# A change to a kernel

A Trainium2 kernel in Tile. Each change is traced through the code before it is run; then its result is given, and at the end why.

## The inputs

From the reference program:

~~~python
kernel_name = 'mk_prb_d1_jaxref_r2_d10c29'
_drawn_inputs = setup_inputs
def setup_inputs(seed: int=0):
    np.random.seed(seed)
    _w = jnp.asarray
    def _L0_attn_setup():
        import jax, jax.numpy as jnp
        import numpy as np
        B, S, D, H = (4, 1024, 512, 16)
        HD = D // H
        key = jax.random.key(seed)
        ks = jax.random.split(key, 5)
        s = 1.0 / np.sqrt(D)
        return {'x': jax.random.normal(ks[0], (B, S, D), dtype=jnp.float32), 'W_attn': jax.random.normal(ks[1], (D, 3 * D), dtype=jnp.float32) * s, 'b_attn': jnp.zeros((3 * D,), dtype=jnp.float32), 'W_proj': jax.random.normal(ks[2], (D, D), dtype=jnp.float32) * s, 'b_proj': jnp.zeros((D,), dtype=jnp.float32)}
    _L0_attn_in = _L0_attn_setup()
    def _L0_ffn_setup():
        import jax, jax.numpy as jnp
        import numpy as np
        BLOCK = 16
        _GRID = jnp.array([0.0, 0.5, 1.0, 1.5, 2.0, 3.0, 4.0, 6.0], dtype=jnp.float32)
        _MID = jnp.array([0.25, 0.75, 1.25, 1.75, 2.5, 3.5, 5.0], dtype=jnp.float32)
        def fp4_quant_dequant(x):
            shape = x.shape
            xb = x.reshape(shape[:-1] + (shape[-1] // BLOCK, BLOCK))
            scale = jnp.max(jnp.abs(xb), axis=-1, keepdims=True) / 6.0
            scale = jnp.maximum(scale, jnp.float32(1e-12))
            xn = xb / scale
            idx = jnp.searchsorted(_MID, jnp.abs(xn))
            q = _GRID[idx] * jnp.sign(xn) * scale
            return q.reshape(shape)
        def fp4_linear(x, w):
            xq = fp4_quant_dequant(x)
            wq = fp4_quant_dequant(w)
            return jnp.einsum('bsk,nk->bsn', xq, wq)
        key = jax.random.key(seed)
        k1, k2, k3, k4 = jax.random.split(key, 4)
        H, I = (512, 1408)
        x = jax.random.normal(k1, (4, 2048, H), dtype=jnp.float32)
        w_gate = jax.random.normal(k2, (I, H), dtype=jnp.float32) * 0.02
        w_up = jax.random.normal(k3, (I, H), dtype=jnp.float32) * 0.02
        w_down = jax.random.normal(k4, (H, I), dtype=jnp.float32) * 0.02
        return {'x': x, 'w_gate': w_gate, 'w_up': w_up, 'w_down': w_down}
    _L0_ffn_in = _L0_ffn_setup()
    _d = {'L0_attn_x': _L0_attn_in['x'], 'L0_attn_W_attn': _L0_attn_in['W_attn'], 'L0_attn_b_attn': _L0_attn_in['b_attn'], 'L0_attn_W_proj': _L0_attn_in['W_proj'], 'L0_attn_b_proj': _L0_attn_in['b_proj'], 'L0_ffn_w_gate': _L0_ffn_in['w_gate'], 'L0_ffn_w_up': _L0_ffn_in['w_up'], 'L0_ffn_w_down': _L0_ffn_in['w_down']}
    _x0 = _d['L0_attn_x']
    _d['L0_attn_x'] = jax.random.normal(jax.random.fold_in(jax.random.key(seed), 1), (8, 1024, 512), dtype=_x0.dtype)
    del _x0
    return _d
def setup_inputs(seed=0):
    import zlib
    import numpy as np
    out = dict(_drawn_inputs(seed))
    spreads = {'L0_attn_b_attn': (0.0, 0.1), 'L0_attn_b_proj': (0.0, 0.1)}
    factors = {}
    for name, (base, spread) in spreads.items():
        noise = np.random.default_rng([zlib.crc32(name.encode()), seed]).standard_normal(out[name].shape)
        drawn = base * np.exp(spread * noise) if base else spread * noise
        out[name] = jnp.asarray(drawn.astype(out[name].dtype))
    for name, factor in factors.items():
        out[name] = (out[name] * factor).astype(out[name].dtype)
    return out
~~~

## The kernel

This version passes the check below. Parts that the changes do not touch are left out, as marked.

~~~python
import itertools
from contextlib import ExitStack
import concourse.bass as bass
import concourse.tile as tile
from concourse import mybir
from concourse.masks import make_causal_mask, make_identity
from concourse._compat import with_exitstack
F32 = mybir.dt.float32
F32R = mybir.dt.float32r
BF16 = mybir.dt.bfloat16
I32 = mybir.dt.int32
AF = mybir.ActivationFunctionType
ALU = mybir.AluOpType
AX = mybir.AxisListType
PSUM = bass.MemoryType.PSUM
DRAM = bass.MemoryType.DRAM
P = 128
HEADS = 16
BLOCK = 16
# ... lines 20 to 34 left out
):
    nc = tc.nc
    B, S, D = x.shape
    I = w_gate.shape[0]
    HD = D // HEADS
    NC = D // P
    NI = I // P
    NT = S // P
    QT = 2
    QW = QT * P
    HPC = P // HD
    HU = 2
    NU = HEADS // HU
    assert NU == NT
    QG = 4
# ... lines 50 to 55 stand in the diff
    const = ctx.enter_context(tc.tile_pool(name="const", bufs=1))
    p1 = ctx.enter_context(tc.tile_pool(name="p1", bufs=1))
    p2 = ctx.enter_context(tc.tile_pool(name="p2", bufs=2))
    p3 = ctx.enter_context(tc.tile_pool(name="p3", bufs=3))
    p4 = ctx.enter_context(tc.tile_pool(name="p4", bufs=4))
# ... lines 61 to 67 stand in the diff
    mask = const.tile([P, P], F32, name="mask")
    make_causal_mask(nc, mask, mask_val=MASKED)
    power = const.tile([P, 1], F32, name="power")
    nc.gpsimd.memset(power, -0.5)
    pick_f = p1.tile([P, HPC, P], F32, name="full")
# ... lines 73 to 79 left out
    zeros = p1.tile([P, W], F32, name="high")
# ... lines 81 to 87 left out
    bv = const.tile([P, NC], F32, name="bv")
    bp = const.tile([P, D], F32, name="bp")
    wgT = const.tile([P, NC, I], F32, name="wgT")
    wuT = const.tile([P, NC, I], F32, name="wuT")
    wdT = const.tile([P, NI, D], F32, name="wdT")
# ... lines 93 to 99 stand in the diff
            waiting_list.append(self)
        def now(self):
            if self.action is not None:
# ... lines 103 to 112 stand in the diff
            self.cols = itertools.cycle(range(0, src.shape[2], 2 * P))
            self.loaded = []
        def load(self):
            if self.count is not None:
                self.count -= 1
                if self.count < 0:
                    return
            col = next(self.cols)
            w = self.pool.tile([P, NC, 2 * P], F32, name=self.name)
            nc.sync.dma_start(out=w, in_=self.src[:, :, col : col + 2 * P])
            self.loaded.append(w)
        def take(self):
            return self.loaded.pop(0)
    ring_a = Ring(p2, "wa", wa_in, B * NT // QT * 3 * D // (2 * P))
    ring_p = Ring(p1, "wp", wp_in)
    def load_biases():
        nc.sync.dma_start(out=bv, in_=b_attn[2 * D : 3 * D].rearrange("(c p) -> p c", p=P))
        nc.sync.dma_start(out=bp, in_=b_proj.partition_broadcast(P))
        wide = p1.tile([P, NC, P], F32, name="xqT")
# ... lines 132 to 169 stand in the diff
            rows, cols = src.shape
            for r in range(0, rows, P):
                for c in range(0, cols, CW):
                    pieces.append((src, dst, r, c, min(CW, cols - c)))
        def load(src, dst, r, c, w):
# ... lines 175 to 193 stand in the diff
    def normed(tl):
        xt = tl.xt
        stats = p4.tile([P, 6], F32, name="stats")
        mv = p4.tile([P, 2], F32, name="mv")
        rstd = p4.tile([P, 1], F32, name="rstd")
        nc.vector.bn_stats(stats, xt)
# ... lines 200 to 249 stand in the diff
                            pq[:, j, :],
                            lhsT=wa[:, c, j * P : (j + 1) * P],
                            rhs=xnT[:, c, :],
                            start=(c == 0),
                            stop=(c == NC - 1),
# ... lines 255 to 257 left out
                full = p1.tile([P, 2, QW], F32, name="full")
                for j in range(2):
                    nc.scalar.activation(
                        full[:, j, :],
                        pq[:, j, :],
                        AF.Identity,
# ... lines 264 to 284 stand in the diff
                        pv[:, i, :],
                        lhsT=xnT[:, c, i * P : (i + 1) * P],
                        rhs=wa[:, c, :],
                        start=(c == 0),
                        stop=(c == NC - 1),
                    )
            ring_a.load()
# ... lines 292 to 303 stand in the diff
            tl = p5.tile([P, HU, W], F32R, name=name)
            for g, piece in enumerate(pieces):
                nc.sync.dma_start(
                    out=tl.bitcast(F32)[g * HD : (g + 1) * HD],
                    in_=un.batch.qk[s, piece, f, r0 * HD : (r0 + HU) * HD, h * W : (h + 1) * W].rearrange(
# ... lines 309 to 314 left out
            v = p4.tile([P, QG, HU * HD], F32, name="vs")
# ... lines 316 to 320 left out
    def maxima(un):
        NK = QG * HU
        neg = p2.tile([P, 3, NK], F32, name="neg")
        for t in range(NT):
            Q, i = t // QG, t % QG
            for r in range(HU):
# ... lines 327 to 333 stand in the diff
                        rhs=un.ks[h][:, r, :n],
                        start=True,
                        stop=True,
# ... lines 337 to 344 stand in the diff
        by_head = lambda a: a.rearrange("p (i r) -> p r i", r=HU)
        nc.vector.tensor_copy(high, neg[:, :2, :])
# ... lines 347 to 359 stand in the diff
            Later(2.5, load)
        def load():
            un.shT = shifts[un.n % 2]
            for q in range(2):
# ... lines 364 to 372 stand in the diff
            waiting = []
            sums = [p1.tile([P, W], F32, name=f"sum{r}") for r in range(HU)]
            def summed(group):
                for r in range(HU):
# ... lines 377 to 387 stand in the diff
                    nc.tensor.matmul(
                        y[row : row + HD, q0:],
                        lhsT=un.vs[h][:, jj, r * HD : (r + 1) * HD],
                        rhs=pr[:, q0:],
                        start=(j < 2),
                        stop=(j >= last - 1),
# ... lines 394 to 407 stand in the diff
                    nc.tensor.matmul(
                        w[:, q0:],
                        lhsT=un.ks[h][:, r, jj * P : (jj + 1) * P],
                        rhs=un.qs[Q][:, r, q0:],
                        start=False,
                        stop=True,
# ... lines 414 to 419 stand in the diff
                            in_=pr[:, q0 : q0 + P],
                            compare_op=ALU.is_ge,
                            fill=0.0,
                            base=0,
# ... lines 424 to 442 stand in the diff
                    nc.tensor.matmul(
                        z[row : row + HD, :],
                        lhsT=ones,
                        rhs=sums[r][:, half * W // 2 : (half + 1) * W // 2],
                        start=True,
                        stop=True,
# ... lines 449 to 459 stand in the diff
                    nc.sync.dma_start(
                        out=un.batch.y[part, f, rows, Q * W : (Q + 1) * W],
                        in_=yu[part * HU * HD : (part + 1) * HU * HD, :],
                    )
                for g in range(2 * HU):
# ... lines 465 to 525 stand in the diff
                    Later(4.0, lambda following=following: load(following))
                for i0, w in chunks:
                    yield Job(tl, i0, w)
        stream = jobs()
        older = []
        while True:
            pair = [job for job in (next(stream, None), next(stream, None)) if job is not None]
            if not pair and not older:
# ... lines 534 to 546 stand in the diff
                if not pair:
# ... lines 548 to 554 stand in the diff
    def finish(tl):
        t = tl.t
        def load_part():
            tl.stored.now()
            part = p3.tile([P, D], F32, name="res")
            nc.sync.dma_start(out=part, in_=tl.part)
            return part
        cols = slice(t * P, (t + 1) * P)
        parts = []
        for part in range(2):
            yT = p1.tile([P, NC, P], F32, name=f"yT{part}")
            nc.sync.dma_start(out=yT, in_=tl.batch.y[part, :, :, cols].rearrange("f p t -> p f t"))
            parts.append(yT)
        yT, more = parts
        inv = p1.tile([P, NC, P], F32, name="inv_y")
        heads = tl.batch.inverses.rearrange("(f u) q r t -> q u r f t", u=HPC // HU)
        for r in range(HPC):
            nc.sync.dma_start(
# ... lines 573 to 584 stand in the diff
                nc.tensor.matmul(po, lhsT=yT[:, c, :], rhs=wp[:, c, :], start=(c == 0), stop=(c == NC - 1))
# ... lines 586 to 595 stand in the diff
            self.v = dram.tile([NT, P, D], F32, name="v_kept")
            self.y = dram.tile([2, NC, P, S], F32, name="y_kept")
            self.sums = dram.tile([NU, 2, 2 * HU, W // 2], F32, name="sums_kept")
            self.inverses = dram.tile([NU, 2, HU, W], F32, name="inv_kept")
    class Job:
        def __init__(self, tl, i0, w):
            self.tl, self.i0, self.w = tl, i0, w
# ... lines 603 to 637 stand in the diff
    def begin(n):
        tl = tiles[n]
        if tl.t == 0:
            batches.append(Batch())
# ... lines 642 to 648 stand in the diff
        nc.sync.dma_start(out=bqk, in_=b_attn[0 : 2 * D].rearrange("(s c p) -> p s c", p=P, c=NC))
# ... lines 650 to 658 stand in the diff
        for un in units:
            un.batch = None
        for n in range(3):
            units[n].batch = batches[0]
        ring_p.load()
        for n, h in ((0, 0), (0, 1), (1, 0)):
# ... lines 665 to 675 stand in the diff
            if n == N - AHEAD + 1:
                for half in range(2):
                    wp = p2.tile([P, NC, 2 * P], F32, name="wa")
                    nc.sync.dma_start(out=wp, in_=wp_in[:, :, half * 2 * P : (half + 1) * 2 * P])
                    resident.append(wp)
            streams = []
# ... lines 682 to 685 left out
            def loads(n=n):
                if n + 1 < N:
                    load_half(units[n + 1], 1)
                if n + 2 < N:
                    load_half(units[n + 2], 0)
                if n + 1 < N:
# ... lines 692 to 701 stand in the diff
                part = (PIECES - EARLY) / LAG * 0.5
                streams.append((up_to(weights_steps, part, late), part))
# ... lines 704 to 718 stand in the diff
_INS = [
# ... lines 720 to 729 left out
def kernel(**inputs):
# ... lines 731 to 737 left out
    for name in _INS:
        a = _np.ascontiguousarray(inputs[name])
        arrays[f"in_{name}_dram"] = a
        args.append(nc.dram_tensor(f"in_{name}_dram", a.shape, _mybir.dt.from_np(a.dtype), kind="ExternalInput").ap())
    for i, (shape, dtype) in enumerate(_OUTS):
        dt = _mybir.dt.from_np(_np.dtype(dtype))
        args.append(nc.dram_tensor(f"out_{i}_dram", shape, dt, kind="ExternalOutput").ap())
# ... lines 745 to 749 left out
~~~

## The check

Each version is built for the chip and then run in the instruction-level simulator with its race detector on. The run must end, and the outputs must be finite and agree with the reference within bounds. A version can fail by a data race, a semaphore race, a deadlock, NaN or inf, wrong values, a read of memory that it has not written, or a refusal by the build. The simulator fills memory that was never written with NaN and refuses most reads of bytes that still belong to an earlier tile. Tile gives a tile its slot at its first write; tiles of one tag take their slots in the order in which the code first writes them, while other ready work may be reordered; a deadlock over slots is found when the kernel is built.

## Change 1, to the kernel above

~~~diff
--- before.py
+++ after.py
@@ -50,6 +50,10 @@
     W = QG * P
     AHEAD = 10
     LAG = 8
+    SPREAD = 1.4
+    HOP = 0.15
+    TABLE = 1.3
+    AHEAD_OF_OTHERS = 0.3
     SCALE = HD**-0.5
     CW = 4 * P
     chunks = [(c, min(CW, I - c)) for c in range(0, I, CW)]
@@ -61,7 +65,7 @@
     p5 = ctx.enter_context(tc.tile_pool(name="p5", bufs=5))
     p8 = ctx.enter_context(tc.tile_pool(name="p8", bufs=8))
     dram = ctx.enter_context(tc.tile_pool(name="dram", bufs=4, space=DRAM))
-    ps_g = ctx.enter_context(tc.tile_pool(name="ps_g", bufs=6, space=PSUM))
+    ps_g = ctx.enter_context(tc.tile_pool(name="ps_g", bufs=1, space=PSUM))
     ps_a = ctx.enter_context(tc.tile_pool(name="ps_a", bufs=1, space=PSUM))
     ident = const.tile([P, P], F32, name="ident")
     make_identity(nc, ident)
@@ -93,7 +97,22 @@
     wa_in = w_attn.rearrange("(c p) f -> p c f", p=P)
     wp_in = w_proj.rearrange("(c p) f -> p c f", p=P)
     clock = [0.0]
+    free = {"act": 0.0, "dve": 0.0, "pool": 0.0}
+    table = [None]
     waiting_list = []
+    def on(engine, us, after=0.0):
+        free[engine] = max(free[engine], clock[0], after + HOP) + us
+        return free[engine]
+    def act(columns, after=0.0, function="other"):
+        if function == "other":
+            function = table[0]
+        switch = TABLE if function != table[0] else 0.0
+        table[0] = function
+        return on("act", 0.1 + 0.00095 * columns + switch, after)
+    def dve(us, after=0.0):
+        return on("dve", us, after)
+    def pool(us, after=0.0):
+        return on("pool", us, after)
     class Later:
         def __init__(self, us, action):
             self.due, self.action = clock[0] + us, action
@@ -103,10 +122,29 @@
                 action, self.action = self.action, None
                 action()
     def passed(us):
-        clock[0] += us
-        for entry in [e for e in waiting_list if e.due <= clock[0]]:
-            waiting_list.remove(entry)
-            entry.now()
+        end = clock[0] + us
+        while True:
+            due = [e for e in waiting_list if e.due <= end]
+            if not due:
+                break
+            first = min(due, key=lambda e: e.due)
+            waiting_list.remove(first)
+            clock[0] = max(clock[0], first.due)
+            first.now()
+        clock[0] = end
+    class Banks:
+        def __init__(self):
+            self.tiles = [ps_g.tile([P, W], F32, name=f"bank{k}") for k in range(6)]
+            self.at = [0.0] * 6
+        def when(self, count):
+            return sorted(self.at)[count - 1] if count else 0.0
+        def take(self):
+            k = self.at.index(min(self.at))
+            self.at[k] = float("inf")
+            return k, self.tiles[k]
+        def back(self, k, time):
+            self.at[k] = time
+    banks = Banks()
     class Ring:
         def __init__(self, pool, name, src, count=None):
             self.pool, self.name, self.src, self.count = pool, name, src, count
@@ -132,38 +170,81 @@
         nc.vector.tensor_copy(wide, bv.unsqueeze(2).broadcast_to([P, NC, P]))
         for half in range(2):
             wp = ring_p.take()
-            pb = ps_g.tile([P, 2 * P], F32, name="g")
+            k, bank = banks.take()
+            pb = bank[:, : 2 * P]
             for c in range(NC):
                 nc.tensor.matmul(pb, lhsT=wide[:, c, :], rhs=wp[:, c, :], start=(c == 0), stop=(c == NC - 1))
             cols = slice(half * 2 * P, (half + 1) * 2 * P)
             nc.vector.tensor_tensor(bp[:, cols], pb, bp[:, cols], ALU.add)
             ring_p.load()
-    def quantised(src, w, xs, spreader=None):
-        nb = w // BLOCK
-        blocks = lambda a: a.rearrange("p (n e) -> p n e", e=BLOCK)
-        spread = lambda a: a.unsqueeze(2).broadcast_to([P, nb, BLOCK])
-        scale = p4.tile([P, CW // BLOCK], F32, name="scale")[:, :nb]
-        inv = p4.tile([P, CW // BLOCK], F32, name="inv")[:, :nb]
-        nc.vector.tensor_reduce(scale, blocks(src), AX.X, ALU.max, apply_absolute_value=True)
-        nc.vector.tensor_scalar(scale, scale, 1.0 / 6.0, 1e-12, ALU.mult, ALU.max)
-        nc.vector.reciprocal(inv, scale)
-        nc.vector.tensor_scalar_mul(inv, inv, 1.0 - 2.0**-24)
-        step = p1.tile([P, CW], F32, name="step")[:, :w]
-        spreader = spreader or nc.vector
-        spreader.tensor_tensor(blocks(xs), blocks(src), spread(inv), ALU.mult)
-        nc.vector.tensor_scalar(
-            step.bitcast(I32), xs.bitcast(I32), 0x7F800000, None, ALU.bitwise_and
-        )
-        nc.vector.tensor_scalar(step, step, 1.0, 1.5 * 2.0**22, ALU.max, ALU.mult)
-        nc.vector.tensor_tensor(xs, xs, step, ALU.add)
-        nc.vector.tensor_tensor(xs, xs, step, ALU.subtract)
-        spreader.tensor_tensor(blocks(xs), blocks(xs), spread(scale), ALU.mult)
-        return xs
-    def transposed(dst, src, n, engine):
-        pt = ps_g.tile([P, 512], F32, name="g")
+            passed(1.8)
+            banks.back(k, dve(0.4))
+    running = []
+    class Quantised:
+        def __init__(self, src, w, xs, after=0.0, helper=False):
+            while len(running) > 1:
+                running[0].done()
+            running.append(self)
+            self.out, self.end = xs, 0.0
+            self.left = []
+            start = max(0.0, after - clock[0])
+            for wide, us, engine, action in self.operations(src, w, xs, helper):
+                us = us + wide * w / CW
+                self.left.append(Later(start, lambda us=us, engine=engine, action=action: self.one(us, engine, action)))
+                start += SPREAD * us
+            self.expected = clock[0] + start
+        def one(self, us, engine, action):
+            action()
+            self.end = on(engine, us, self.end)
+        def ready(self):
+            return self.expected if any(e.action for e in self.left) else self.end
+        def done(self):
+            for entry in self.left:
+                entry.now()
+            if self in running:
+                running.remove(self)
+            return self.out
+        def operations(self, src, w, xs, helper):
+            nb = w // BLOCK
+            blocks = lambda a: a.rearrange("p (n e) -> p n e", e=BLOCK)
+            spread = lambda a: a.unsqueeze(2).broadcast_to([P, nb, BLOCK])
+            scale = p4.tile([P, CW // BLOCK], F32, name="scale")[:, :nb]
+            inv = p4.tile([P, CW // BLOCK], F32, name="inv")[:, :nb]
+            step = p2.tile([P, CW], F32, name="step")[:, :w]
+            spreader, name, cost = (nc.gpsimd, "pool", 1.1) if helper else (nc.vector, "dve", 0.68)
+            def scales():
+                nc.vector.tensor_scalar(scale, scale, 1.0 / 6.0, 1e-12, ALU.mult, ALU.max)
+                nc.vector.reciprocal(inv, scale)
+                nc.vector.tensor_scalar_mul(inv, inv, 1.0 - 2.0**-24)
+            def powers():
+                nc.vector.tensor_scalar(
+                    step.bitcast(I32), xs.bitcast(I32), 0x7F800000, None, ALU.bitwise_and
+                )
+                nc.vector.tensor_scalar(step, step, 1.0, 1.5 * 2.0**22, ALU.max, ALU.mult)
+            return [
+                (
+                    0.65,
+                    0.0,
+                    "dve",
+                    lambda: nc.vector.tensor_reduce(
+                        scale, blocks(src), AX.X, ALU.max, apply_absolute_value=True
+                    ),
+                ),
+                (0.15, 0.55, "dve", scales),
+                (cost, 0.0, name, lambda: spreader.tensor_tensor(blocks(xs), blocks(src), spread(inv), ALU.mult)),
+                (0.9, 0.0, "dve", powers),
+                (0.67, 0.0, "dve", lambda: nc.vector.tensor_tensor(xs, xs, step, ALU.add)),
+                (0.67, 0.0, "dve", lambda: nc.vector.tensor_tensor(xs, xs, step, ALU.subtract)),
+                (cost, 0.0, name, lambda: spreader.tensor_tensor(blocks(xs), blocks(xs), spread(scale), ALU.mult)),
+            ]
+    def transposed(dst, src, n):
+        k, bank = banks.take()
         for i in range(n):
-            nc.tensor.transpose(pt[:, i * P : (i + 1) * P], src[:, i * P : (i + 1) * P], ident)
-        engine(dst, pt[:, : n * P].rearrange("p (n e) -> p n e", e=P))
+            nc.tensor.transpose(bank[:, i * P : (i + 1) * P], src[:, i * P : (i + 1) * P], ident)
+        nc.scalar.copy(dst, bank[:, : n * P].rearrange("p (n e) -> p n e", e=P))
+        end = act(n * P, clock[0] + 0.11 * n)
+        banks.back(k, end)
+        return end
     def weights_quantised():
         pieces = []
         for src, dst in ((w_gate, wgT), (w_up, wuT), (w_down, wdT)):
@@ -175,19 +256,19 @@
             raw = p3.tile([P, CW], F32, name="hid")[:, :w]
             nc.sync.dma_start(out=raw, in_=src[r : r + P, c : c + w])
             return raw
-        loaded = [load(*piece) for piece in pieces[:2]]
+        loaded = [load(*piece) for piece in pieces[:3]]
         done = []
+        yield 0.0, clock[0] + 4.0, 0
         for k, piece in enumerate(pieces):
-            if k + 2 < len(pieces):
-                loaded.append(load(*pieces[k + 2]))
             raw = loaded.pop(0)
-            done.append((piece, quantised(raw, piece[4], raw, nc.gpsimd)))
-            yield 0.0
-            if k > 0 or k == len(pieces) - 1:
-                for (_, dst, r, c, w), wq in done[: 2 if k == len(pieces) - 1 else 1]:
-                    transposed(dst[:, c // P : (c + w) // P, r : r + P], wq, w // P, nc.scalar.copy)
-                done.pop(0)
-            yield 0.5
+            done.append((piece, Quantised(raw, piece[4], raw, helper=k < EARLY)))
+            while len(done) > (1 if k + 1 < len(pieces) else 0):
+                (_, dst, r, c, w), wq = done.pop(0)
+                yield 0.0, wq.ready(), 1
+                transposed(dst[:, c // P : (c + w) // P, r : r + P], wq.done(), w // P)
+                if len(pieces) > k + 2:
+                    loaded.append(load(*pieces[k + 2]))
+                yield 0.11 * w / P, 0.0, 0, 0.5
     def load_tokens(tl):
         tl.xt = p2.tile([P, D], F32, name="xt")
         nc.sync.dma_start(out=tl.xt, in_=x[tl.b, tl.t * P : (tl.t + 1) * P, :])
@@ -200,50 +281,55 @@
         nc.vector.bn_aggr(mv, stats)
         nc.vector.tensor_scalar_add(rstd, mv[:, 1:2], EPS)
         nc.gpsimd.tensor_tensor(rstd, rstd, power, ALU.pow)
+        yield 0.0, pool(0.6, dve(1.05)), 0
         nc.vector.tensor_scalar(xt, xt, mv[:, 0:1], rstd, ALU.subtract, ALU.mult)
+        tl.ready = dve(0.6)
         if tl.n >= NT:
-            tl.xs = quantised(xt, D, p1.tile([P, CW], F32, name="xs"))
+            tl.xs = Quantised(xt, D, p1.tile([P, CW], F32, name="xs"))
     def prepare(tl):
         i = tl.t % QT
         if i == 0:
             tl.batch.xnT = p1.tile([P, NC, QW], F32, name="xnT")
-        transposed(tl.batch.xnT[:, :, i * P : (i + 1) * P], tl.xt, NC, nc.scalar.copy)
-        yield 0.5
+        yield 0.0, tl.ready, 1
+        end = transposed(tl.batch.xnT[:, :, i * P : (i + 1) * P], tl.xt, NC)
+        yield 0.45, 0.0, 0
         if tl.n >= NT:
             yield from keep_quantised(tl, tl.xs)
         if tl.n + 2 < N:
             load_tokens(tiles[tl.n + 2])
         if tl.n + 1 < N:
-            normed(tiles[tl.n + 1])
+            yield from normed(tiles[tl.n + 1])
         if i == QT - 1:
-            yield from project(tl.batch, tl.t // QT)
+            yield from project(tl.batch, tl.t // QT, end)
     def prepare_late(tl):
         xt = p3.tile([P, D], F32, name="res")
         nc.sync.dma_start(out=xt, in_=x[tl.b, tl.t * P : (tl.t + 1) * P, :])
         tl.xt = xt
-        yield 0.5
-        normed(tl)
-        xq = quantised(tl.xt, D, tl.xt)
-        yield 2.0
+        yield 0.0, clock[0] + 4.0, 0
+        yield from normed(tl)
+        xq = Quantised(tl.xt, D, tl.xt, tl.ready)
         yield from keep_quantised(tl, xq)
     kept = []
     stored = []
     def settle(entries):
         while entries:
-            entries.pop().now()
+            entries.pop(0).now()
     def keep_quantised(tl, xq):
+        yield 0.0, xq.ready(), 1
         settle(kept)
         xqT = p1.tile([P, NC, P], F32, name="xqT")
-        transposed(xqT, xq, NC, nc.scalar.copy)
+        end = transposed(xqT, xq.done(), NC)
         tl.xq = dram.tile([P, NC, P], F32, name="xq_kept", bufs=AHEAD + LAG + 4)
-        kept.append(Later(2.0, lambda: nc.sync.dma_start(out=tl.xq, in_=xqT)))
-        yield 0.5
-    def project(batch, g):
+        kept.append(Later(end - clock[0] + 0.5, lambda: nc.sync.dma_start(out=tl.xq, in_=xqT)))
+        yield 0.45, 0.0, 0
+    def project(batch, g, after):
         xnT = batch.xnT
+        yield 0.0, after, 1
         for s in range(2):
             for f in range(0, NC, 2):
                 wa = ring_a.take()
-                pq = ps_g.tile([P, 2, QW], F32, name="g")
+                k, bank = banks.take()
+                pq = bank.rearrange("p (j t) -> p j t", j=2)
                 for j in range(2):
                     for c in range(NC):
                         nc.tensor.matmul(
@@ -264,21 +350,27 @@
                         bias=bqk[:, s, f + j : f + j + 1],
                         scale=SCALE if s == 0 else 1.0,
                     )
+                    end = act(QW, clock[0] + 1.7 * (j + 1))
+                banks.back(k, end)
                 high = p1.tile([P, 2, QW], F32R, name="high")
                 low = full.bitcast(F32R)
-                nc.vector.tensor_copy(high, full)
-                nc.vector.tensor_tensor(low, full, high.bitcast(F32), ALU.subtract)
+                def split(full=full, high=high, low=low):
+                    nc.vector.tensor_copy(high, full)
+                    nc.vector.tensor_tensor(low, full, high.bitcast(F32), ALU.subtract)
+                    dve(1.1)
                 def store(s=s, f=f, high=high, low=low):
                     for piece, part in ((0, high), (1, low)):
                         nc.sync.dma_start(
                             out=batch.qk[s, piece, f : f + 2, :, g * QW : (g + 1) * QW].rearrange("f p t -> p f t"),
                             in_=part.bitcast(F32),
                         )
-                stored.append(Later(4.0, store))
-                yield 3.4
+                stored.append(Later(end - clock[0] - 0.3, split))
+                stored.append(Later(end - clock[0] + 2.0, store))
+                yield 3.44, 0.0, 1
         for f in range(0, NC, 2):
             wa = ring_a.take()
-            pv = ps_g.tile([P, QT, 2 * P], F32, name="g")
+            k, bank = banks.take()
+            pv = bank.rearrange("p (i t) -> p i t", i=QT)
             for i in range(QT):
                 for c in range(NC):
                     nc.tensor.matmul(
@@ -292,12 +384,14 @@
             settle(stored)
             v_out = p1.tile([P, QT, 2 * P], F32, name="full")
             nc.scalar.copy(v_out, pv)
+            end = act(W, clock[0] + 3.44)
+            banks.back(k, end)
             def store(f=f, v_out=v_out):
                 nc.sync.dma_start(
                     out=batch.v[g * QT : (g + 1) * QT, :, f * P : (f + 2) * P].rearrange("t p e -> p t e"), in_=v_out
                 )
-            stored.append(Later(3.0, store))
-            yield 3.4
+            stored.append(Later(end - clock[0] + 0.5, store))
+            yield 3.44, 0.0, 1
     def load_half(un, h):
         f, r0 = un.u * HU // HPC, un.u * HU % HPC
         for name, s, pieces, lst in (("qs", 0, (0, 0, 1, 1), un.qs), ("ks", 1, (0, 1, 0, 1), un.ks)):
@@ -327,7 +421,9 @@
                 k = i * HU + r
                 for h in range(Q + 1):
                     n = W if h < Q else (i + 1) * P
-                    sc = ps_g.tile([P, W], F32, name="g")
+                    bank, sc = banks.take()
+                    cost = max(0.11, n * 0.000444)
+                    end = clock[0] + cost
                     nc.tensor.matmul(
                         sc[:, :n],
                         lhsT=un.qs[Q][:, r, i * P : (i + 1) * P],
@@ -337,8 +433,11 @@
                     )
                     if h == Q:
                         nc.vector.tensor_tensor(sc[:, n - P : n], sc[:, n - P : n], mask, ALU.add)
+                        end = dve(0.3, end)
                     nc.vector.tensor_reduce(neg[:, Q + h, k : k + 1], sc[:, :n], AX.X, ALU.max, negate=True)
-                    yield n * 0.00044
+                    end = dve(0.08 + 0.00105 * n, end)
+                    banks.back(bank, end)
+                    yield cost, 0.0, 1
         nc.vector.tensor_tensor(neg[:, 1, :], neg[:, 1, :], neg[:, 2, :], ALU.min)
         high = p2.tile([P, 2, NK], F32R, name="neg_high")
         stat = p2.tile([P, 2, 2, HU, QG], F32, name="stat")
@@ -347,13 +446,14 @@
         for q in range(2):
             nc.vector.tensor_copy(stat[:, 0, q], by_head(high.bitcast(F32)[:, q, :]))
             nc.vector.tensor_tensor(stat[:, 1, q], by_head(neg[:, q, :]), stat[:, 0, q], ALU.subtract)
-        yield 0.6
         rows = 2 * 2 * NK
-        pt = ps_g.tile([P, W], F32, name="g")
+        yield 0.0, dve(1.1), 1, 0.3
+        bank, pt = banks.take()
         nc.tensor.transpose(pt[:rows, :P], stat.rearrange("p e q r i -> p (e q r i)"), ident)
         statT = p2.tile([rows, P], F32, name="statT")
         nc.scalar.copy(statT, pt[:rows, :P])
-        yield 0.3
+        end = act(P, clock[0] + 0.15)
+        banks.back(bank, end)
         def store():
             un.shift = dram.tile([2, 2, HU, W], F32, name="shift_kept")
             nc.sync.dma_start(out=un.shift.rearrange("e q r (i p) -> (e q r i) p", p=P), in_=statT)
@@ -364,9 +464,13 @@
                 for r in range(HU):
                     row = (q * HU + r) * HD
                     nc.sync.dma_start(out=un.shT.bitcast(F32)[row : row + 2, :], in_=un.shift[:, q, r, :])
-        Later(2.0, store)
+            un.ready = clock[0] + 4.0
+        Later(end - clock[0] + 0.5, store)
+        yield 0.15, 0.0, 0, 0.3
     def weigh(un):
         f, r0 = un.u * HU // HPC, un.u * HU % HPC
+        emptied = 0.0
+        yield 0.0, un.ready, 2
         for Q in range(2):
             y = ps_a.tile([P, W], F32, name="y")
             last = (Q + 1) * QG - 1
@@ -377,11 +481,12 @@
                     prs = [(pr, q0) for _, s, pr, q0 in group if s == r]
                     if group[0][0] == 0:
                         nc.gpsimd.tensor_tensor(sums[r], prs[0][0], prs[1][0], ALU.add)
+                        pool(1.35)
                     else:
                         for pr, q0 in prs:
+                            pool(0.1 + (W - q0) * 0.0024)
                             nc.gpsimd.tensor_tensor(sums[r][:, q0:], sums[r][:, q0:], pr[:, q0:], ALU.add)
             def weighted():
-                spent = 0.35
                 for j, r, pr, q0 in waiting:
                     h, jj = j // QG, j % QG
                     row = (j % 2 * HU + r) * HD
@@ -394,14 +499,14 @@
                         skip_group_check=True,
                         tile_position=(0, row),
                     )
-                    spent += (W - q0) * 0.00044
-                return spent
+                return 0.3 + (W - min(q0 for _, _, _, q0 in waiting)) * 0.0017
+            ready = 0.0
             for j in range(last + 1):
                 h, jj = j // QG, j % QG
                 q0 = jj * P if h == Q else 0
                 fresh = []
                 for r in range(HU):
-                    w = ps_g.tile([P, W], F32, name="g")
+                    bank, w = banks.take()
                     nc.tensor.matmul(
                         w[:, q0:], lhsT=pick[:, Q * HU + r, :], rhs=un.shT[:, q0:], start=True, stop=False
                     )
@@ -414,6 +519,9 @@
                     )
                     pr = p8.tile([P, W], F32, name="pr")
                     nc.scalar.activation(pr[:, q0:], w[:, q0:], AF.Exp)
+                    cost = max(0.22, (W - q0) * 0.00089)
+                    end = act(W - q0, clock[0] + cost * (r + 1), "exp")
+                    banks.back(bank, end)
                     if h == Q:
                         nc.gpsimd.affine_select(
                             out=pr[:, q0 : q0 + P],
@@ -424,19 +532,26 @@
                             pattern=[[1, P]],
                             channel_multiplier=-1,
                         )
+                        end = pool(0.37, end)
                     if j == 1 and q0 > 0:
                         nc.gpsimd.memset(pr[:, :q0], 0.0)
+                        end = pool(0.2)
                     fresh.append((j, r, pr, 0 if j < 2 else q0))
-                yield (W - q0) * 0.00044 * 4
                 if j % 2 == 0 and waiting:
-                    yield weighted()
+                    yield 2 * cost, max(ready, emptied), 0
+                    yield weighted(), 0.0, 2
                     waiting = []
+                else:
+                    yield 2 * cost, 0.0, 2 if j < last else 0
                 waiting += fresh
+                ready = end
                 if j % 2 == 1:
                     summed(waiting)
-            yield 0.8
-            spent = weighted()
-            z = ps_g.tile([P, W // 2], F32, name="g")
+            added = free["pool"]
+            yield 0.0, max(ready, emptied), 0
+            yield weighted(), added, 1
+            bank, full_z = banks.take()
+            z = full_z[:, : W // 2]
             for r in range(HU):
                 for half in range(2):
                     row = (r * 2 + half) * HD
@@ -449,11 +564,13 @@
                         skip_group_check=True,
                         tile_position=(0, row),
                     )
-            yield spent + 0.45
-            yu = p2.tile([P, W], F32, name="yu")
+            yu = p1.tile([P, W], F32, name="yu")
             nc.scalar.copy(yu, y)
+            emptied = act(W)
             zs = p2.tile([P, W // 2], F32, name="zs")
             nc.scalar.copy(zs, z)
+            end = act(W // 2, clock[0] + 0.65)
+            banks.back(bank, end)
             def store(Q=Q, yu=yu, zs=zs):
                 rows = slice(r0 * HD, (r0 + HU) * HD)
                 for part in range(2):
@@ -465,61 +582,77 @@
                     nc.sync.dma_start(out=un.batch.sums[un.u, Q, g : g + 1, :], in_=zs[g * HD : g * HD + 1, :])
                 if Q == 1:
                     Later(8.0, invert)
-            Later(4.0, store)
-            yield 0.0
+            Later(end - clock[0] + 0.5, store)
+            yield 0.65, 0.0, 2
         def invert():
             flat = HU * S // P
             z = p2.tile([P, flat], F32, name="z")
             nc.sync.dma_start(out=z, in_=un.batch.sums[un.u].rearrange("q g (p e) -> (q g p) e", e=flat))
-            nc.vector.reciprocal(z, z)
             inverses = un.batch.inverses[un.u].rearrange("q r (p e) -> (q r p) e", e=flat)
-            Later(12.0, lambda: nc.sync.dma_start(out=inverses, in_=z))
+            Later(5.0, lambda: nc.vector.reciprocal(z, z))
+            Later(8.0, lambda: nc.sync.dma_start(out=inverses, in_=z))
     def load(tl):
         tl.xqT = p3.tile([P, NC, P], F32, name="xqT_in")
         nc.sync.dma_start(out=tl.xqT, in_=tl.xq)
+        tl.there = clock[0] + 4.0
     def network(tiles):
+        emptied = [0.0]
         def turn(job):
+            yield 0.0, job.hq.ready(), 1
             job.hqT = p2.tile([P, CW // P, P], F32, name="hqT")
-            transposed(job.hqT[:, : job.w // P, :], job.hq, job.w // P, nc.scalar.copy)
-            yield 0.5
+            job.turned = transposed(job.hqT[:, : job.w // P, :], job.hq.done(), job.w // P)
+            yield 0.11 * job.w / P, 0.0, 0
         def down(job):
             tl = job.tl
+            yield 0.0, max(job.turned, emptied[0] if job.i0 == 0 else 0.0), 0
             if job.i0 == 0:
                 tl.acc = ps_a.tile([P, D], F32, name="acc")
                 tl.xr = p3.tile([P, D], F32, name="res")
                 nc.sync.dma_start(out=tl.xr, in_=x[tl.b, tl.t * P : (tl.t + 1) * P, :])
-                nc.gpsimd.tensor_tensor(tl.xr, tl.xr, bp, ALU.add)
+                def with_bias():
+                    nc.gpsimd.tensor_tensor(tl.xr, tl.xr, bp, ALU.add)
+                    pool(1.35)
+                tl.biased = Later(6.0, with_bias)
             for j in range(job.w // P):
                 i = job.i0 // P + j
                 nc.tensor.matmul(
                     tl.acc, lhsT=job.hqT[:, j, :], rhs=wdT[:, i, :], start=(i == 0), stop=(i == NI - 1)
                 )
+                if i == NI - 1:
+                    xr = tl.xr
+                    tl.biased.now()
+                    nc.vector.tensor_tensor(xr, tl.acc, xr, ALU.add)
+                    emptied[0] = dve(0.7, clock[0] + 0.86)
+                    tl.part = dram.tile([P, D], F32, name="part_kept", bufs=NT + 8)
+                    tl.stored = Later(
+                        emptied[0] - clock[0] + 1.0, lambda: nc.sync.dma_start(out=tl.part, in_=xr)
+                    )
                 if j % 2 == 1 or j == job.w // P - 1:
-                    yield 0.86 * (j % 2 + 1)
-            if i == NI - 1:
-                xr = tl.xr
-                nc.vector.tensor_tensor(xr, tl.acc, xr, ALU.add)
-                tl.part = dram.tile([P, D], F32, name="part_kept", bufs=NT + 8)
-                tl.stored = Later(8.0, lambda: nc.sync.dma_start(out=tl.part, in_=xr))
-            yield 0.1
+                    yield 0.86 * (j % 2 + 1), 0.0, 0
         def product(job, wT):
-            job.g = ps_g.tile([P, CW], F32, name="g")
+            yield 0.0, job.tl.there, 1
+            job.bank, g = banks.take()
+            job.g = g[:, : job.w]
             for c in range(NC):
                 nc.tensor.matmul(
-                    job.g[:, : job.w],
+                    job.g,
                     lhsT=job.tl.xqT[:, c, :],
                     rhs=wT[:, c, job.i0 : job.i0 + job.w],
                     start=(c == 0),
                     stop=(c == NC - 1),
                 )
-                if c % 2 == 1:
-                    yield 1.7 * job.w / CW
+                if c == 1:
+                    yield 1.72 * job.w / CW, 0.0, 0
         def gated(job):
             job.hid = p3.tile([P, CW], F32, name="hid")[:, : job.w]
-            nc.scalar.activation(job.hid, job.g[:, : job.w], AF.Silu)
+            nc.scalar.activation(job.hid, job.g, AF.Silu)
+            job.gated = act(job.w, clock[0] + 1.72 * job.w / CW, "silu")
+            banks.back(job.bank, job.gated)
         def hidden(job):
-            nc.vector.tensor_tensor(job.hid, job.hid, job.g[:, : job.w], ALU.mult)
-            job.hq = quantised(job.hid, job.w, job.hid)
+            nc.vector.tensor_tensor(job.hid, job.hid, job.g, ALU.mult)
+            end = dve(0.65, max(job.gated, clock[0] + 1.72 * job.w / CW))
+            banks.back(job.bank, end)
+            job.hq = Quantised(job.hid, job.w, job.hid, end)
         def jobs():
             for tl, following in zip(tiles, tiles[1:] + [None]):
                 if following is not None:
@@ -534,13 +667,16 @@
                 return
             for job in pair:
                 yield from product(job, wgT)
-            for job in pair:
-                gated(job)
+                if job is pair[-1]:
+                    for each in pair:
+                        gated(each)
+                yield 1.72 * job.w / CW, 0.0, 0
             if older:
                 yield from down(older[0])
             for k, job in enumerate(pair):
                 yield from product(job, wuT)
                 hidden(job)
+                yield 1.72 * job.w / CW, 0.0, 0
                 if k == 0 and older[1:]:
                     yield from turn(older[1])
             if older[1:]:
@@ -548,7 +684,6 @@
                     yield from turn(older[1])
                 yield from down(older[1])
             if pair:
-                yield 0.5
                 yield from turn(pair[0])
             older = pair
     resident = []
@@ -573,12 +708,14 @@
                 out=inv[r * HD : (r + 1) * HD],
                 in_=heads[t // QG, r // HU, r % HU, :, t % QG * P : (t % QG + 1) * P].partition_broadcast(HD),
             )
+        part = load_part() if tl.part is not None else None
+        yield 0.0, clock[0] + 6.0, 0, 1.0
         nc.vector.tensor_tensor(yT, yT, more, ALU.add)
         nc.vector.tensor_tensor(yT, yT, inv, ALU.mult)
-        yield 3.0
-        part = load_part() if tl.part is not None else None
+        yield 0.0, dve(1.4), 1, 1.0
         for half in range(2):
-            po = ps_g.tile([P, 2 * P], F32, name="g")
+            k, bank = banks.take()
+            po = bank[:, : 2 * P]
             cols = slice(half * 2 * P, (half + 1) * 2 * P)
             wp = resident[half] if resident else ring_p.take()
             for c in range(NC):
@@ -586,10 +723,15 @@
             if not resident:
                 ring_p.load()
             if part is None:
+                while tl.stored is None:
+                    yield 0.0, clock[0] + 1.0, 0
                 part = load_part()
+                yield 0.0, clock[0] + 4.0, 0
             nc.vector.tensor_tensor(part[:, cols], po, part[:, cols], ALU.add)
-            yield 1.7
-        Later(6.0, lambda: nc.sync.dma_start(out=out[tl.b, t * P : (t + 1) * P, :], in_=part))
+            end = dve(0.42, clock[0] + 1.72)
+            banks.back(k, end)
+            yield 1.72, 0.0 if resident else clock[0] + 6.0, 1
+        Later(end - clock[0] + 0.5, lambda: nc.sync.dma_start(out=out[tl.b, t * P : (t + 1) * P, :], in_=part))
     class Batch:
         def __init__(self):
             self.qk = dram.tile([2, 2, NC, P, S], F32, name="qk_kept")
@@ -603,35 +745,62 @@
     class Tile:
         def __init__(self, n):
             self.n, self.b, self.t = n, n // NT, n % NT
-            self.part = None
+            self.part, self.stored, self.ready, self.there = None, None, 0.0, 0.0
     class Unit:
         def __init__(self, n):
             self.n, self.b, self.u = n, n // NU, n % NU
-            self.qs, self.ks, self.vs, self.shT = [], [], [], None
-    def run(step):
-        for cost in step:
+            self.qs, self.ks, self.vs, self.shT, self.ready = [], [], [], None, 0.0
+    def merge(streams):
+        live = [Stream(total, steps) for total, steps in ((t, s) for s, t in streams)]
+        while live:
+            least = min(s.share() for s in live)
+            start = lambda s: max(s.ready, banks.when(s.banks))
+            near = [s for s in live if s.share() - least < AHEAD_OF_OTHERS] or live
+            now = [s for s in near if start(s) <= clock[0] + 0.05]
+            if now:
+                s = min(now, key=Stream.share)
+            else:
+                s = min(near, key=start)
+                if start(s) == float("inf"):
+                    s = min(live, key=start)
+                if start(s) > clock[0]:
+                    passed(start(s) - clock[0])
+            if not s.step():
+                live.remove(s)
+    class Stream:
+        def __init__(self, total, steps):
+            self.total, self.steps = total, steps
+            self.done, self.ready, self.banks = 0.0, 0.0, 0
+        def share(self):
+            return self.done / self.total
+        def step(self):
+            said = next(self.steps, None)
+            if said is None:
+                return False
+            cost, self.ready, self.banks = said[:3]
+            self.done += said[-1] if len(said) > 3 else cost
             passed(cost)
-    def merge(streams):
-        live = [[0.0, total, step] for step, total in streams]
-        while live:
-            s = min(live, key=lambda s: s[0] / s[1])
-            try:
-                cost = next(s[2])
-                s[0] += cost
-                passed(cost)
-            except StopIteration:
-                live.remove(s)
-    def up_to(step, total, over=[0.0]):
+            return True
+    def run(steps):
+        merge([(steps, 1.0)])
+    def up_to(steps, total, over=[0.0]):
         total += over[0]
         spent = 0.0
+        if steps in said_last:
+            yield (0.0,) + said_last[steps]
         while spent < total:
-            cost = next(step, None)
-            if cost is None:
+            said = next(steps, None)
+            if said is None:
+                said_last.pop(steps, None)
                 return
-            spent += cost
-            yield cost
+            said_last[steps] = said[1:3]
+            spent += said[-1] if len(said) > 3 else said[0]
+            yield said
         over[0] = total - spent
+    said_last = {}
     N = B * NT
+    PIECES = sum((w.shape[0] // P) * -(-w.shape[1] // CW) for w in (w_gate, w_up, w_down))
+    EARLY = PIECES // 2
     tiles = [Tile(n) for n in range(N)]
     units = [Unit(n) for n in range(N)]
     batches = []
@@ -642,7 +811,13 @@
         tl.batch = batches[tl.b]
         return prepare(tl)
     with tc.manual_schedule(
-        engines={mybir.EngineType.PE, mybir.EngineType.Activation, mybir.EngineType.SP}
+        engines={
+            mybir.EngineType.PE,
+            mybir.EngineType.Activation,
+            mybir.EngineType.DVE,
+            mybir.EngineType.Pool,
+            mybir.EngineType.SP,
+        }
     ):
         load_tokens(tiles[0])
         load_tokens(tiles[1])
@@ -650,9 +825,7 @@
         nc.vector.tensor_scalar_mul(bqk[:, 0, :], bqk[:, 0, :], SCALE)
         ring_a.load()
         ring_a.load()
-        normed(tiles[0])
-        PIECES = sum((w.shape[0] // P) * -(-w.shape[1] // CW) for w in (w_gate, w_up, w_down))
-        EARLY = PIECES // 2
+        run(normed(tiles[0]))
         weights_steps = weights_quantised()
         head = itertools.chain(*[begin(n) for n in range(NT)])
         merge([(head, 10.7 * NT), (up_to(weights_steps, EARLY * 0.5, [0.0]), EARLY * 0.5)])
@@ -665,11 +838,11 @@
             load_half(units[n], h)
         load_values(units[0])
         net = network(tiles)
-        TILE = sum(2 * 3.4 * w / CW + w / P * 0.86 + 0.85 for _, w in chunks)
+        TILE = sum(4 * 1.72 * w / CW + w / P * 0.97 for _, w in chunks)
         def first_maxima():
-            yield 3.0
+            yield 0.0, clock[0] + 6.0, 1
             yield from maxima(units[0])
-        merge([(itertools.chain(begin(NT), begin(NT + 1)), 22.0), (first_maxima(), 8.0)])
+        merge([(itertools.chain(begin(NT), begin(NT + 1)), 22.0), (first_maxima(), 4.7)])
         load_biases()
         late = [0.01]
         for n in range(N):
@@ -692,10 +865,10 @@
                     load_values(units[n + 1])
             Later(1.0, loads)
             if n + AHEAD < N:
-                streams.append((begin(n + AHEAD), 21.5 if n % QT == QT - 1 else 4.0))
+                streams.append((begin(n + AHEAD), 21.6 if n % QT == QT - 1 else 3.0))
             if n >= LAG + 2:
-                streams.append((finish(tiles[n - LAG - 2]), 6.4))
-            streams.append((weigh(units[n]), 18.0))
+                streams.append((finish(tiles[n - LAG - 2]), 5.5))
+            streams.append((weigh(units[n]), 17.5))
             if n >= LAG:
                 streams.append((up_to(net, TILE), TILE))
             else:
@@ -704,15 +877,15 @@
                 if n == LAG - 1:
                     Later(20.0, lambda: load(tiles[0]))
                 for tl in tiles[n * NT // LAG : (n + 1) * NT // LAG]:
-                    streams.append((prepare_late(tl), 1.5))
+                    streams.append((prepare_late(tl), 0.5))
             if n + 1 < N:
-                streams.append((maxima(units[n + 1]), 7.0))
+                streams.append((maxima(units[n + 1]), 6.0))
             merge(streams)
         for n in range(N, N + LAG):
             some = [finish(tiles[m]) for m in ([n - LAG - 2] if n == N else []) + [n - LAG - 1]]
-            merge([(up_to(net, TILE), TILE), (itertools.chain(*some), 6.4 * len(some))])
+            merge([(up_to(net, TILE), TILE), (itertools.chain(*some), 5.5 * len(some))])
         end = finish(tiles[N - 1])
-        passed(next(end))
+        next(end), next(end), next(end)
         run(net)
         run(end)
         passed(100.0)
~~~

### Trace

1. Hunks, in order.
   - Constants SPREAD, HOP, TABLE, AHEAD_OF_OTHERS.
   - `ps_g` goes from bufs=6 with one tag to bufs=1 with six names `bank0..5`.
   - A per-engine time model, `passed` in due order, and class `Banks`.
   - `quantised` becomes `Quantised`, seven `Later` operations. `step` moves p1 to p2.
   - `transposed` returns `end`; `weights_quantised` (three loads ahead), `normed`, `prepare`, `prepare_late`, `keep_quantised` and `project` yield tuples. `split` is deferred.
   - `maxima` and `weigh` use banks. `yu` moves p2 to p1. `invert`'s reciprocal is deferred.
   - `network`, `finish`, `merge`, `Stream` and `up_to` are new or rewritten. DVE and Pool join `manual_schedule`.

2. Space. PSUM holds six one-bank tiles plus `y` and `acc`, 8 banks of 2 KiB, exactly the 16 KiB per partition that the Trainium skill gives. In SBUF `step` adds 2 KiB and `yu` gives 2 KiB back, so the net is zero.

3. Can `take` hand out a bank still in use? With all six at inf, `index(min(...))` would return bank 0. Holders across a yield: `product` keeps `job.bank` until `gated` or `hidden`, at most two for a pair. `finish` keeps one while it waits for `tl.stored`. `project`, `maxima`, `weigh` and `transposed` call `back` before any yield. The maximum is 3 held, and `weigh` takes its two one after the other, each returned at once. A bank returned at a modelled time is still one long-lived tile, so real order comes from tracked accesses.

4. `hid`, 3 slots. Weights load pieces 0, 1, 2. At k=1 piece 0 is transposed, then piece 3 loads. At k=31 piece 33 loads, and at k=32 `34 > 34` is false. Every load follows its slot's last read. In the network two new `hid` tiles coexist only with `older[1].hid`: 3 tiles.

5. Do weights finish before the network takes `hid`? PIECES = 11 + 11 + 12 = 34, EARLY = 17. Each piece counts 0.5. The first call spends 8.5, which is 17 pieces. Eight calls of 1.0625 plus 0.01 ask for 8.51 against 8.5 left, so the last call meets None and the generator is exhausted in the n = 7 merge. Closed.

6. `step` and `scale`. `while len(running) > 1: running[0].done()` leaves at most two running, against 2 and 4 slots. Each object's seven operations have rising due times, `passed` takes the minimum due, and `done` goes in list order. In-place `xs` is therefore in dependence order. `xs` (p1) for tile n+1 is made after `keep_quantised` of tile n called `done()`. `xt` for n+2 is loaded after that too.

7. `full` and `high`. `split` is due at end-0.3 and `store` at end+2.0, and `settle` now pops from the front, so the split precedes the store on both paths. The printed `settle(stored)` stands before `v_out`. The one for the pq loop lies in left-out lines 255 to 257.

8. Is a DRAM load emitted before its store? The last v store of the head is due at about 3.44+0.15+0.59+0.5 = 4.7 us, but only 3.44 passes, so it can still be pending at `load_values(units[0])`. That store has f=2, columns 256 to 511. Unit 0 is the first two heads, columns 0 to 63, stored with f=0 and settled before the f=2 tile. The q and k stores are settled by then as well. No unwritten bytes are read.

9. `shT` before `weigh`. For unit 0 the store is due about 0.52+0.5 = 1.02 us after the final transpose, and `load` 2.5 later, 3.52 in all. `yield 0.15` and the two `passed(1.8)` of `load_biases` give 3.75. Tight, but later. For other units maxima costs about 4.9 against a total of 6.0, so it ends near share 0.8 of a merge of tens of microseconds. Closed.

10. Can `merge` spin? `finish` may yield zero cost while `tl.stored is None`, and `near` drops streams 0.3 or more ahead of the least. In the tail, `finish` sits at share 2/5.5 = 0.36, so the network may run to 0.66. TILE = 29.59. Even tile 0 gets its part at cost 14.2+19.69+6.02+1.72 = 41.63, share 0.41 of the second TILE. Odd tile 1 gets it at 72.08, share 0.44 of the third. The pattern repeats every two tiles (73.38 = 14.2 + 59.18). Both are below 0.66. In the main loop tile n-LAG-2 is already done. At n=N the chained total 11 puts the stall near 0.68, bound 0.98. For the last tile the part is already set, so three `next(end)` stop at the `yield 1.72` of the first half with its bank given back, and `run(net)` has all six. No spin.

11. Other slots. `res`: two `xr` overlap only until `stored` (about 2.5 us), plus one `part`: 3. `yu` p1: its store fires about 2 us on, well before the next Q's end. `xqT`: `settle(kept)` directly precedes each write, and at `load_biases` the last kept store fired during the 20 us projection. `z`: load at 0, reciprocal at 5, store at 8, in order. `hqT`: `older[0]` is down before `older[1]` is turned, within 2.
   - `acc` is rewritten after the DVE read is emitted, because only a later `down` of the same `network` generator rewrites it. `tl.biased.now()` precedes that add.

12. Operand legality. Pool gets only SBUF operands (`xr`, `bp`, `blocks(xs)`, `sums`), since the Trainium skill says GpSimd cannot touch PSUM. The `xr` add with `tl.acc` is on VectorE with one PSUM input. Two matmul groups in one bank (`pq`, `pv`, `po`) run one after another, so a later start clears bits only of a finished group.

13. With five engines in written order, a stall needs a slot whose last reader is written later, and steps 4, 6, 7 and 11 find none. Arithmetic is unchanged. The access with the tightest timing is `weigh`'s first read of `un.shT` for unit 0, closed in any case by `while units[n].shT is None: passed(0.5)` ahead of it. Next is the `finish` wait, closed by 0.44 against 0.66. The forecast is a pass, with the remaining risk in slot order under the fully manual schedule.

Verdict before the run: it passes the check (chance of passing: 83 in 100).

### Result

The version passed the check. It also gave the right result on a Trainium2 chip.

## Why change 1 passed

A near version deadlocked:

~~~text
DeadlockException: Deadlock detected!
Tile hid_464 (needed by I-465, InstDMACopy from kernel.py::257) is waiting for a slot of tag 'hid' (without tag= or offset=, a tile's tag is its name) of pool 'p3' (bufs=3); all of that tag's slots are held by hid_388, hid_410, hid_445.
Tile full_509 (needed by I-510, InstActivation from kernel.py::346) is waiting for a slot of tag 'full' (without tag= or offset=, a tile's tag is its name) of pool 'p1' (bufs=1); all of that tag's slots are held by full_485.
If the tiles on a line above must be live at the same time, raise bufs= for their tag or give some of them another tag.
  line 918, in kernel: with _tile.TileContext(nc) as tc:
~~~

From that version to this one:

~~~diff
--- before.py
+++ after.py
@@ -257,10 +257,8 @@
             nc.sync.dma_start(out=raw, in_=src[r : r + P, c : c + w])
             return raw
-        loaded = [load(*piece) for piece in pieces[:2]]
+        loaded = [load(*piece) for piece in pieces[:3]]
         done = []
         yield 0.0, clock[0] + 4.0, 0
         for k, piece in enumerate(pieces):
-            if k + 2 < len(pieces):
-                loaded.append(load(*pieces[k + 2]))
             raw = loaded.pop(0)
             done.append((piece, Quantised(raw, piece[4], raw, helper=k < EARLY)))
@@ -269,4 +267,6 @@
                 yield 0.0, wq.ready(), 1
                 transposed(dst[:, c // P : (c + w) // P, r : r + P], wq.done(), w // P)
+                if len(pieces) > k + 2:
+                    loaded.append(load(*pieces[k + 2]))
                 yield 0.11 * w / P, 0.0, 0, 0.5
     def load_tokens(tl):
~~~

The place most open to a stall is `hid`: pool `p3`, three slots, in `weights_quantised`, now merged with `project` while PE, Activation, DVE, Pool and SP all keep written order. Here pieces 0, 1 and 2 load first. Piece k+2 loads only after `transposed(...)` of piece k-1, the last reader of the slot it takes. At k=1 piece 3 follows piece 0's transposes.

The near version issued `load(*pieces[k + 2])` at the top of the loop. From k=1 on, piece k+2's DMA stood on SP before piece k-1's transposes, and `yield 0.0, wq.ready(), 1` let `project` write its own work between them. The message does not say which piece `hid_464` is. The message shows both waits: `hid_464` (I-465, a DMA copy) with all three slots held, and `full_509` (I-510, an activation) behind `full_485`.

The cycle is likely this. SP stands at I-465, so the later store that would free `full_485` cannot issue. Activation stands at I-510. PE, in order, never gets to run the transposes that free a `hid` slot. The message names the two waits, not that PE link.

The safe rule comes from the code and the message: on queues held in written order, write a slot's last reader before the instruction that takes the slot again. The reverse order does not deadlock by itself: the kernel before change 1 also loaded piece k+2 ahead of piece k-1's transposes, with PE, Activation and SP in written order and only `yield 0.0` between, and it passed. It can close a cycle when another stream's work on those queues is written in between.

The trace in hindsight. The forecast was right. Step 4 decided it: it ran k=1, 31 and 32 and found each load after its slot's last read. Step 13 stated the matching rule for five ordered engines. The counts of 34 pieces, TILE 29.59, and part costs 41.63 and 72.08 recount correctly. One figure in step 11 is off: `only until `stored` (about 2.5 us)` is at least 0.86+0.15+0.7+1.0 = 2.71 us; the slot finding stands. Step 12 wrongly lists `po` among banks with two matmul groups: `finish` takes a bank for each half and runs one group in it, so only `pq` and `pv` of the three have two; the legality finding stands. Step 7 left the settle before the `pq` split to left-out lines. Step 9's 3.52 us assumes Activation has no backlog. The pass settles both doubts for this schedule, and the `finish` wait in step 10.

To carry over. When a change puts more engines under written order and interleaves generators, check for each prefetch that the last reader of the slot it will take is written before the prefetch, with no yield to another stream in between that reverses this.
